# Transformer block: decayed linear attention plus gated feed-forward with ternary weights

A Trainium2 kernel in Tile, and a series of changes to it. Each change is traced through the code, then its result is given.

The kernel walks through 8 blocks of 512 tokens, 48 steps each; in every step it issues a piece of the feed-forward, a piece of each running `att_half`, and whatever `later` and `place` have put down for that step. Values that need more than fp16 are kept as a high and a low fp16 part, and the PE sums their products in the PSUM pools `ps_f` (4 banks), `ps_a` (3) and `ps_s` (1). Block 0 converts the weights while it computes, block 1 uses the down weights directly and reads the gate and up weights back from the DRAM tile `gu_d`, the sums for `up_seven` are formed in blocks 1 and 2, and later blocks reload all weights from the DRAM tiles `gu_d` and `wd_d`. Tile inserts the waits and hands out the slots of each tag; from the end of step 44 on, `in_order` keeps the Vector, Scalar, GpSimd and Sync queues in written order, and `T.matmul` keeps the PE in program order.

## The inputs

The reference program's inputs, by name, type and shape:

~~~text
L0_attn_x: float32 [4, 1024, 512]
L0_attn_qkv_w: float32 [1536, 512]
L0_attn_qkv_norm_w: float32 [512]
L0_attn_proj_w: float32 [512, 512]
L0_attn_proj_norm_w: float32 [512]
L0_attn_norm_w: float32 [512]
L0_attn_s: float32 [16]
L0_ffn_w_gate: float32 [2048, 512]
L0_ffn_w_up: float32 [2048, 512]
L0_ffn_w_down: float32 [512, 2048]
~~~

## The kernel

This version passes the check below. Parts that the changes do not touch are left out, as marked.

~~~python
import math
from contextlib import ExitStack, contextmanager
import concourse.bass as bass
import concourse.tile as tile
from concourse import bass_isa, mybir
from concourse.bass import ds, ts
from concourse.masks import make_identity
from concourse._compat import with_exitstack
F16 = mybir.dt.float16
F32 = mybir.dt.float32
I32 = mybir.dt.int32
AF = mybir.ActivationFunctionType
ALU = mybir.AluOpType
AX = mybir.AxisListType
P = 128
EXPMASK = 0x7F800000
RMS_EPS = 1.1920928955078125e-07
XS = 2.0**8
QS = 2.0**-4
SCS = 2.0**-20
STS = 2.0**-25
VS = 2.0**-11
@with_exitstack
def block_kernel(ctx, tc, x, qkv_w, qkv_nwT, proj_w, proj_nwT, proj_nw, norm_w, s, w_gu, w_down, out):
    nc = tc.nc
    B, N, C = x.shape
    HID = w_down.shape[0]
    H = s.shape[0]
    D = C // H
    CC = C // P
    NJ = HID // P
    HB = 512
    NB = B * N // HB
    NBB = N // HB
    UT = 256
    xf = x.rearrange("b n c -> (b n) c")
    of = out.rearrange("b n c -> (b n) c")
    const = ctx.enter_context(tc.tile_pool(name="const", bufs=1))
    dram = ctx.enter_context(tc.tile_pool(name="dram", bufs=1, space=bass.MemoryType.DRAM))
    wk = ctx.enter_context(tc.tile_pool(name="wk", bufs=2))
    ps_f = ctx.enter_context(tc.tile_pool(name="ps_f", bufs=4, space=bass.MemoryType.PSUM))
    ps_s = ctx.enter_context(tc.tile_pool(name="ps_s", bufs=1, space=bass.MemoryType.PSUM))
    ps_a = ctx.enter_context(tc.tile_pool(name="ps_a", bufs=3, space=bass.MemoryType.PSUM))
    uid = [0]
    def nm(base):
        uid[0] += 1
        return f"{base}_{uid[0]}"
    def ct(shape, dt, name):
        return const.tile(shape, dt, tag=name, name=name)
    def wt(shape, dt, tag, bufs=2):
        return wk.tile(shape, dt, tag=tag, name=nm(tag), bufs=bufs)
    def bank(pool, shape=(P, 512), dt=F32):
        t = {id(ps_f): "f", id(ps_s): "s", id(ps_a): "a"}[id(pool)]
        return pool.tile(list(shape), dt, tag=t, name=nm("ps" + t))
    V, A, G, SY = nc.vector, nc.scalar, nc.gpsimd, nc.sync
    queues = {e.engine: None for e in (V, A, G, SY)}
    traced = [0]
    def in_order(keep=True):
        new = nc.cur_bb.bb.instructions
        for i in new[traced[0] :]:
            if i.engine in queues:
                prev = queues[i.engine]
                if keep and prev is not None and prev is not i:
                    tc.add_manual_dep(
                        i,
                        prev.name,
                        mybir.DependencyInfo(mybir.DependencyClass.NoSync, mybir.DependencyReason.DATA),
                        reason="written order",
                    )
                queues[i.engine] = i
        traced[0] = len(new)
    FIRST, LOADS, LAST = range(3)
    due, now = ({}, {}, {}), [0]
    def later(steps, *fns, last=False):
        due[LAST if last else FIRST].setdefault(now[0] + steps, []).extend(fns)
    def run_due(part):
        for fn in due[part].pop(now[0], ()):
            fn()
    moved = {}
    def place(lo, hi, size, fn):
        at = min(range(lo, hi + 1), key=lambda t: sum(moved.get(t + i, 0) * w for i, w in ((-1, 1), (0, 2), (1, 1))))
        moved[at] = moved.get(at, 0) + size
        due[LOADS].setdefault(at, []).append(fn)
        return at
    class T:
        @staticmethod
        def matmul(*a, **k):
            tc.keep_in_program_order(nc.tensor.matmul(*a, **k))
        @staticmethod
        def transpose(*a, **k):
            tc.keep_in_program_order(nc.tensor.transpose(*a, **k))
    @contextmanager
    def after(inss):
        with ExitStack() as st:
            for i in inss:
                st.enter_context(tc.issue_after(i))
            yield
    def pow2floor(ap):
        V.tensor_scalar(ap.bitcast(I32), ap.bitcast(I32), EXPMASK, None, ALU.bitwise_and)
    def col_sums(q, k):
        t = bank(ps_a)
        T.matmul(t[:, :k], ones, q, start=True, stop=True)
        return t[:, :k]
# ... lines 104 to 108 left out
    gu_d = dram.tile([P, NJ // 2, 2, 8, 2, 2, P], F16, tag="gu_d", name="gu_d")
    wd_d = dram.tile([P, NJ // 2, 2, 2, C], F16, tag="wd_d", name="wd_d")
# ... lines 111 to 126 left out
    S = ct([D, H, D], F32, "S")
    Sst = ct([3 * D, H, D], F16, "Sst")
    asum = ct([P, 16], F32, "asum")
    def t32():
        return wt([P, 512], F32, "t32", 14)
    def t16():
        return wt([P, 512], F16, "t16", 11)
    def v3(t):
        return t.rearrange("p (c q) -> p c q", q=P)
    pin = []
    def query_minus_key():
        dif = t32()[:, :P]
        G.iota(dif, [[1, P]], base=0, channel_multiplier=-1, allow_small_or_imprecise_dtypes=True)
        return dif
# ... lines 141 to 158 left out
    def masks(quads):
        for qd in quads:
            G.tensor_tensor(
                mask[:, 4 * qd : 4 * qd + 4, :],
                mask[:, 4 * qd : 4 * qd + 4, :],
                causal.unsqueeze(1).to_broadcast([P, 4, P]),
                ALU.mult,
            )
    xin = {}
    def load_x(c):
        xt = t32()
        SY.dma_start(xt, xf[c * P : (c + 1) * P, :])
        return xt
    HOLD = {"qst": (4, 1), "kst": (4, 1), "qhl": (2, 1), "khl": (2, 1)}
    def load_rows(src, tags):
        got, r = [], 0
        for tag in tags:
            n, bufs = HOLD[tag]
            t = wt([P, n, C], F32, tag, bufs)
            SY.dma_start(t, src[r * P : (r + n) * P, :].rearrange("(n p) d -> p n d", p=P))
            got += [t[:, i, :] for i in range(n)]
            r += n
        return got
# ... lines 182 to 190 left out
    def load_norms():
        SY.dma_start(wts[:, 0, :], qkv_nwT)
        SY.dma_start(wts[:, 1, :], proj_nwT)
    def norm_sums():
        V.tensor_reduce(wmx, wts, AX.X, ALU.max, apply_absolute_value=True)
    def norm_tops():
        pt = bank(ps_a)
        for n in range(2):
            T.transpose(pt[:1, n * P : (n + 1) * P], wmx[:, n : n + 1], ident)
        V.tensor_reduce(top, pt[:1, : 2 * P].rearrange("p (a q) -> p a q", q=P), AX.X, ALU.max)
    def norm_scales():
        pb = bank(ps_a)
        T.matmul(pb[:, :2], ones[:1, :], top, start=True, stop=True)
        V.tensor_scalar(wmr, pb[:, :2], 1e-20, None, ALU.max)
        V.reciprocal(wmr, wmr)
        pow2floor(wmr)
        V.tensor_scalar(wmr, wmr, 2.0**10, None, ALU.mult)
        V.tensor_copy(ps_sc, wmr[:, 1:2])
        V.tensor_scalar(nwT, wts[:, 0, :], wmr[:, 0:1], 1.0 / XS, ALU.mult, ALU.mult)
# ... lines 210 to 227 left out
    def sumabs(k, src, dst):
        if k % 2 == 0:
            A.activation(junk, src, AF.Abs, accum_out=dst)
        else:
            V.tensor_reduce(dst, src, AX.X, ALU.add, apply_absolute_value=True)
    def tern_tile(src, sc, dst):
        neg = t16()
        V.tensor_scalar(neg, src, sc[:, 2:3], None, ALU.is_lt)
        V.scalar_tensor_tensor(dst, src, sc[:, 1:2], neg, ALU.is_gt, ALU.subtract)
# ... lines 237 to 257 left out
    def prep_proj_w(pw):
        yield from tern_scale(pw, 1.0 * C * C, 12)
        psc = tsc[12]
        V.reciprocal(spp, ps_sc)
        V.tensor_scalar(spp, spp, psc[:, 0:1], None, ALU.mult)
        yield
        for i in range(4):
            with after(pin):
                tern_tile(pw[i], psc, wpT[:, i, :])
            yield
    NG = NJ // 2
# ... lines 269 to 276 left out
    def wd_tile(hh, shape=(P, 2, 2, C)):
        return wt(list(shape), F16, *(("ghl", 8) if hh else ("wda", 4)))
    def raw_pair(g, kind):
        if kind == 2:
            return [t32(), t32()]
        if g == 0 and kind == 0 or g % 2:
            t = wt([P, 2, C], F32, *(("ghl", 8) if g else ("kn", 1)))
            return [t[:, 0, :], t[:, 1, :], t]
        return [t32() if g else wt([P, C], F32, "x16", 9) for _ in range(2)]
# ... lines 286 to 322 left out
    def inverse(dst, src, by):
        bits = 254 + round(math.log2(by)) << 23
        V.tensor_scalar(dst.bitcast(I32), src.bitcast(I32), -1.0, float(bits), ALU.mult, ALU.add)
    def raw_of(j, f):
        return gu_d[:, j // 2, :, ((0, 4), (7, 5))[j % 2][f]]
# ... lines 328 to 353 left out
    def half_scales(hh):
        gs = slice(hh * NG // 2, (hh + 1) * NG // 2)
        q = wt([P, NG // 2 + 1], F32, "gh2", 1)
        V.tensor_reduce(q[:, 0:1], cg[:, gs], AX.X, ALU.min)
        inverse(c2[:, hh : hh + 1], q[:, 0:1], 1 / XS)
        V.tensor_scalar(q[:, 1:], icg[:, gs], q[:, 0:1], XS, ALU.mult, ALU.mult)
        V.tensor_tensor(bsc[:, gs], bsc0[:, gs], q[:, 1:], ALU.mult)
# ... lines 361 to 398 left out
    def turned(src, dst):
        xn2 = wt([P, 2 * C], F16, "x16", 9).rearrange("p (n c) -> p n c", n=2)
        A.copy(xn2[:, 0, :], src)
        return (
            lambda: V.tensor_tensor(xn2[:, 1, :], src, xn2[:, 0, :], ALU.subtract),
            lambda: SY.dma_start_transpose(dst, xn2.rearrange("p n c -> p (n c)")),
        )
    def ln_plan(b, end):
# ... lines 407 to 411 left out
        lnst[b] = (rs, xts)
        def load(k):
            xts.append(load_x(4 * b + k))
        def stats(k):
            st = wt([P, 6], F32, "st")
            V.bn_stats(st, xts[k])
            V.bn_aggr(mv[:, k, :], st)
        def root(dst, square, src, eps):
            G.tensor_scalar(square, src, eps, None, ALU.add)
            G.tensor_tensor(dst, square, mhalf[:, :4], ALU.pow)
        def roots():
            root(rs[:, 0, :], rs[:, 0, :], mv[:, :, 1], 1e-5)
            G.tensor_scalar(rs[:, 4, :], rs[:, 0, :], XS, None, ALU.mult)
        def roots2():
            V.scalar_tensor_tensor(nb, mv[:, :, 0], -1.0, rs[:, 4, :], ALU.mult, ALU.mult)
            G.tensor_tensor(rs[:, 1, :], rs[:, 0, :], rs[:, 0, :], ALU.mult)
            G.tensor_tensor(rs[:, 1, :], rs[:, 1, :], mv[:, :, 1], ALU.mult)
            root(rs[:, 1, :], rs[:, 5, :], rs[:, 1, :], RMS_EPS)
            G.tensor_scalar(rs[:, 2, :], rs[:, 1, :], QS, None, ALU.mult)
            G.tensor_tensor(rs[:, 3, :], rs[:, 1, :], rs[:, 1, :], ALU.mult)
            G.tensor_scalar(rs[:, 3, :], rs[:, 3, :], QS * VS, None, ALU.mult)
        def scaled(k):
            A.activation(xts[k], xts[k], AF.Identity, bias=nb[:, k : k + 1], scale=rs[:, 4, k : k + 1])
        def sums(k):
            (b11, b21), (b12, b22) = ([xts[i][:, f * UT : (f + 1) * UT] for f in range(2)] for i in (k, k + 2))
            t12, t34 = ts_[k] = [t32() for _ in range(2)]
            def minus(*args):
                for dst, x, y in args:
                    G.tensor_tensor(dst, x, y, ALU.subtract)
            minus((t12[:, :UT], b12, b11), (t12[:, UT:], b22, t12[:, :UT]))
            later(1, lambda: minus((t34[:, :UT], b22, b12), (t34[:, UT:], b21, t12[:, UT:])), last=True)
        def split(n):
            src, k = plan[n]
            if n == 0:
                blk[b] = [wt([P, 2, CC, HB], F16, "xT", 1), None, rs]
                if b > 1:
                    blk[b] += [wd_tile(0, (P, 2, 2, 2, UT)) for _ in range(2)]
            cols = slice(k * P, (k + 1) * P)
            if src is None:
                turns[n] = turned(xts[k], blk[b][0][:, :, :, cols].rearrange("p n c t -> p (n c) t"))
            else:
                turns[n] = turned(ts_[k][src], blk[b][3 + src][:, :, :, :, cols].rearrange("p n i c t -> p (n i c) t"))
        turns, ts_ = {}, {}
        plan = [(None, k) for k in range(4)]
        if b > 1:
            plan[2:2] = [(src, k) for k in range(2) for src in range(2)]
        first, lo = b == 1, 0
        for k in range(4):
            e = now[0] + end - 21 + k
            if first:
                later(end - 13, lambda k=k: load(k))
            else:
                lo = place(max(lo, e - 6), e, 0.7, lambda k=k: load(k))
            later(end - (10 - k // 2 if first else 18 - k), lambda k=k: stats(k), last=True)
            later(end - (6 - k // 2 if first else 12 - k % 2), lambda k=k: scaled(k), last=True)
        for k in range(0 if first else 2):
            later(end - 8 + 2 * k, lambda k=k: sums(k), last=True)
        for n in range(len(plan)):
            at_ = end - (4, 4, 2, 2)[n] if first else end - 8 + n
            later(at_ - 1, lambda n=n: split(n), last=True)
            later(at_, lambda n=n: turns[n][0](), last=not first)
            later(at_ if first else at_ + 1, lambda n=n: turns[n][1]())
        later(end - (8 if first else 14), roots, last=True)
        later(end - (7 if first else 13), roots2, last=True)
    def make_h(b, half):
        xT = blk[b][0]
        hsl = slice(half * UT, (half + 1) * UT)
        h = wt([P, 2, CC, UT], F16, "h", 1)
        blk[b][1] = h
        th = [t32().rearrange("p (c t) -> p c t", c=2) for _ in range(2)]
        for cp in range(2):
            cs = slice(2 * cp, 2 * cp + 2)
            G.tensor_tensor(th[cp], xT[:, 0, cs, hsl], xT[:, 1, cs, hsl], ALU.add)
        def split(cp):
            for c in range(2 * cp, 2 * cp + 2):
                t, w = th[cp][:, c % 2, :], nwT[:, c : c + 1]
                A.activation(h[:, 0, c, :], t, AF.Copy, scale=w)
                later(int(b > 0), lambda c=c, t=t, w=w: low(c, t, w), last=True)
        def low(c, t, w):
            V.scalar_tensor_tensor(h[:, 1, c, :], t, w, h[:, 0, c, :], ALU.mult, ALU.subtract)
        for cp in range(2):
            later(2 + cp if b else 1, lambda cp=cp: split(cp), last=bool(b))
    def att_half(b, half):
        _, h, rs = blk[b][:3]
        hhi, hlo = h[:, 0], h[:, 1]
        g0 = b * 4 + half * 2
        qst = wt([P, 4, CC, UT], F16, "qst", 1)
        kst = wt([P, 4, CC, UT], F16, "kst", 1)
        qhl = wt([P, 2, CC, UT], F16, "qhl", 1)
        khl = wt([P, 2, CC, UT], F16, "khl", 1)
        qhi, qlo = qhl[:, 0], qhl[:, 1]
        khi, klo = khl[:, 0], khl[:, 1]
        kn = wt([P, 2, CC, 2, P], F16, "kn", 1)
        def spread(i, src, dst, sel):
            sd = dram.tile([P, 2 * CC * UT], F16, tag=f"sd{i}", name=nm("sd"), bufs=2)
            sv = sd.rearrange("(h d) f -> d h f", d=D)
            def store():
                SY.dma_start(sd, src.rearrange("p a c t -> p (a c t)"))
            def rows():
                for a in range(2):
                    SY.dma_start_transpose(
                        kn[:, a].rearrange("p c k q -> p (c k) q"), khl[:, a].rearrange("p c t -> p (c t)")
                    )
            def load():
                for g in range(3):
                    SY.dma_start(
                        dst[D * g : D * g + D].rearrange("p h c t -> p h (c t)"),
                        sv[:, :, sel[g] * CC * UT : (sel[g] + 1) * CC * UT],
                    )
            later(1, store, last=True)
            later(2, load)
            if i == 3:
                later(3, rows, last=True)
        for i in range(4):
            dhi, dlo = (qhi, qlo) if i < 2 else (khi, klo)
            pair = slice(2 * (i % 2), 2 * (i % 2) + 2)
            pq = bank(ps_a, (P, 2, UT))
            for n in range(2):
                w = slice((2 * i + n) * P, (2 * i + n + 1) * P)
                for c in range(CC):
                    T.matmul(pq[:, n, :], wqkT[:, c, w], hhi[:, c, :], start=(c == 0), stop=False)
                    T.matmul(pq[:, n, :], wqkT[:, c, w], hlo[:, c, :], start=False, stop=(c == CC - 1))
            A.activation(dhi[:, pair, :], pq, AF.Copy, scale=QS)
            later(
                1,
                lambda pq=pq, hi=dhi[:, pair, :], lo=dlo[:, pair, :]: V.scalar_tensor_tensor(
                    lo, pq, QS, hi, ALU.mult, ALU.subtract
                ),
            )
            if i % 2 == 1:
                spread(i, qhl if i == 1 else khl, qst if i == 1 else kst, (0, 1, 0) if i == 1 else (0, 0, 1))
            yield
        vs, vrs = [], []
        for k in range(2):
            pv = bank(ps_a)
            kk = half * 2 + k
            hs = slice(k * P, (k + 1) * P)
            for c in range(CC):
                T.matmul(pv, hhi[:, c, hs], wvT[:, c, :], start=(c == 0), stop=False)
                T.matmul(pv, hlo[:, c, hs], wvT[:, c, :], start=False, stop=(c == CC - 1))
            vhl = wt([P, 2 * C], F16, "x16", 9).rearrange("p (h a d) -> p h a d", a=2, d=D)
            pvh = pv.rearrange("p (h d) -> p h d", d=D)
            A.activation(vhl[:, :, 0, :], pvh, AF.Copy, scale=rs[:, 2, kk : kk + 1])
            def low(vhl=vhl, pvh=pvh, kk=kk):
                V.scalar_tensor_tensor(
                    vhl[:, :, 1, :], pvh, rs[:, 2, kk : kk + 1], vhl[:, :, 0, :], ALU.mult, ALU.subtract
                )
            later(1, low)
            vs.append(vhl)
            if (g0 + k) % (N // P) < N // P - 1:
                vr, vrh, vrl = t32(), t16(), t16()
                def decayed(vr=vr, pvh=pvh, kk=kk):
                    V.scalar_tensor_tensor(
                        vr.rearrange("p (h d) -> p h d", d=D), pvh, rs[:, 3, kk : kk + 1], lamrev, ALU.mult, ALU.mult
                    )
                def split(vr=vr, vrh=vrh, vrl=vrl):
                    A.copy(vrh, vr)
                    G.tensor_tensor(vrl, vr, vrh, ALU.subtract)
                later(1, decayed)
                later(2, split, last=True)
                vrs.append((vrh, vrl))
            else:
                vrs.append(None)
            yield
        ek = wt([P, 2], F32, "ek")
        later(2, lambda: G.tensor_scalar(ek, rs[:, 5, half * 2 : half * 2 + 2], ekap, 1e36, ALU.mult, ALU.min), last=True)
        class Chunk:
            pass
        cs = []
        for k in range(2):
            u = Chunk()
# ... lines 583 to 592 left out
        def scores(u, qd):
            pss = bank(ps_s, (P, 4, P))
            for hq in range(4):
                T.matmul(pss[:, hq, :], kst[: 3 * D, hq, qd, u.tsl], qst[: 3 * D, hq, qd, u.tsl], start=True, stop=True)
            sm = v3(t32())
            V.scalar_tensor_tensor(sm, pss, u.rk, mask[:, 4 * qd : 4 * qd + 4, :], ALU.mult, ALU.mult)
            smh, sml = u.sm[qd] = v3(t16()), v3(t16())
            def split():
                A.copy(smh, sm)
                G.tensor_tensor(sml, sm, smh, ALU.subtract)
            later(1, split)
        def intra(u, qd):
            if qd == 0:
                u.o = t32()
            if qd % 2 == 0:
                u.pa = bank(ps_a, (P, 8, 2, D))
            smh, sml = u.sm.pop(qd)
            for hq in range(4):
                h = 4 * qd + hq
                pa = u.pa[:, h % 8].rearrange("p a d -> p (a d)")
                T.matmul(pa, smh[:, hq, :], u.vhl[:, h].rearrange("p a d -> p (a d)"), start=True, stop=False)
                T.matmul(pa[:, :D], sml[:, hq, :], u.vhl[:, h, 0, :], start=False, stop=True)
            if qd % 2:
                pa, oh = u.pa, u.o.rearrange("p (h d) -> p h d", d=D)[:, 4 * qd - 4 : 4 * qd + 4, :]
                if u.first:
                    A.copy(oh, pa[:, :, 1, :])
                else:
                    oc = u.oc.rearrange("p (h d) -> p h d", d=D)[:, 4 * qd - 4 : 4 * qd + 4, :]
                    later(1, lambda: V.tensor_tensor(oh, pa[:, :, 1, :], oc, ALU.add))
                later(1, lambda: V.tensor_tensor(oh, pa[:, :, 0, :], oh, ALU.add))
        def cross(u):
            if u.first:
                return
            px = bank(ps_a, (P, H, D))
            for h in range(H):
                T.matmul(px[:, h, :], qst[: 3 * D, h % 4, h // 4, u.tsl], Sst[:, h, :], start=True, stop=True)
            u.oc = t32()
            V.tensor_tensor(u.oc.rearrange("p (h d) -> p h d", d=D), px, lamt, ALU.mult)
        def state(u):
            pkv = bank(ps_a, (P, CC, P))
            for c in range(CC):
                ch = slice(c * P, (c + 1) * P)
                kh, kl = u.kn[:, 0, c, :], u.kn[:, 1, c, :]
                vh, vl = (v[:, ch] for v in u.vr)
                T.matmul(pkv[:, c, :], kh, vh, start=True, stop=False)
                T.matmul(pkv[:, c, :], kh, vl, start=False, stop=False)
                T.matmul(pkv[:, c, :], kl, vh, start=False, stop=True)
            for hq in range(4):
                dg = pkv[32 * hq : 32 * hq + 32, :, 32 * hq : 32 * hq + 32]
                Sq = S.rearrange("p (q r) d -> p q r d", r=4)[:, :, hq, :]
                if u.first:
                    V.tensor_copy(Sq, dg)
                else:
                    V.tensor_tensor(Sq, Sq, dg, ALU.add)
            def split():
                A.activation(Sst[:D], S, AF.Copy, scale=STS / VS)
                A.activation(Sst[D : 2 * D], S, AF.Copy, scale=STS / VS)
            def low():
                V.scalar_tensor_tensor(Sst[2 * D :], S, STS / VS, Sst[:D], ALU.mult, ALU.subtract)
            later(1, split, last=True)
            later(2, low, last=True)
            later(4, lambda: G.tensor_tensor(S, S, lamT, ALU.mult))
        def norms(u):
            o = u.o
            sq = wt([P, 3], F32, "sq")
            o2 = u.o3 = t32()
            f = sq[:, 2:3]
            def weighed():
                G.tensor_tensor(o2, o, nw_bc, ALU.mult)
            def squares():
                A.activation(junk, o, AF.Square, scale=(RMS_EPS / C) ** 0.5, accum_out=sq[:, 0:1])
                A.activation(junk, o2, AF.Square, scale=(1.0 / C) ** 0.5, accum_out=sq[:, 1:2])
            def root():
                G.tensor_tensor(f, sq[:, 0:1], u.ek, ALU.add)
                G.tensor_tensor(f, f, sq[:, 1:2], ALU.add)
                G.tensor_tensor(f, f, mhalf[:, :1], ALU.pow)
            def scaled():
                V.scalar_tensor_tensor(u.o3, o2, f, pnw_bc, ALU.mult, ALU.mult)
            for i, fn in enumerate((weighed, squares, root, scaled)):
                later(1 + i, fn, last=True)
            if u.g < B * N // P - 2:
                on = wt([P, 2 * C], F16, "x16", 9).rearrange("p (a c) -> p a c", a=2)
                oT = wt([P, 2 * C], F16, "x16", 9).rearrange("p (a c t) -> p a c t", a=2, t=P)
                u.oh, u.ol = oT[:, 0], oT[:, 1]
                def split():
                    A.copy(on[:, 0, :], u.o3)
                    G.tensor_tensor(on[:, 1, :], u.o3, on[:, 0, :], ALU.subtract)
                def over():
                    SY.dma_start_transpose(
                        oT.rearrange("p a c t -> p (a c) t"), on.rearrange("p a c -> p (a c)")
                    )
                later(5, split, last=True)
                later(6, over, last=True)
        def turn(u):
            if u.g < B * N // P - 2:
                return
            pt = bank(ps_a, (P, CC, P))
            for c in range(CC):
                T.transpose(pt[:, c, :], u.o3[:, c * P : (c + 1) * P], ident)
            u.oh, u.ol = v3(t16()), v3(t16())
            A.copy(u.oh, pt)
            V.tensor_tensor(u.ol, pt, u.oh, ALU.subtract)
        def proj(u):
            pp = bank(ps_a)
            for c in range(CC):
                T.matmul(pp, u.oh[:, c, :], wpT[:, c, :], start=(c == 0), stop=False)
                T.matmul(pp, u.ol[:, c, :], wpT[:, c, :], start=False, stop=(c == CC - 1))
            later(1, lambda: add_acc(u.g, pp, spp))
        u0, u1 = cs
        order = [(u, qd) for qd in range(4) for u in cs]
        yield
        yield
        for i in range(len(order) + 4):
            if i >= 4:
                intra(*order[i - 4])
            if i < len(order):
                scores(*order[i])
            if i in (0, 5):
                cross(cs[i // 5])
            if i in (2, 10) and not cs[i // 8].last:
                state(cs[i // 8])
            if i >= 10:
                norms(cs[i - 10])
            yield
        for i in range(4):
            yield
        turn(u0)
        yield
# ... lines 721 to 728 left out
    def ffn_up(b, j, gu, bs, done):
        xT = blk[b][0]
        xhi, xlo = xT[:, 0], xT[:, 1]
        for kind in range(2):
# ... lines 733 to 738 left out
            if kind == 0:
                sl = t32()
                pa = A.activation(sl, pm, AF.Silu, scale=ug[:, j // 2 : j // 2 + 1])
            else:
                gf = t32()
                pv = V.scalar_tensor_tensor(gf, pm, bs[:, j // 2 : j // 2 + 1], sl, ALU.mult, ALU.mult)
                pin[:] = [pa.ins, pv.ins]
                done(j, gf)
                if b or j >= NJ - 4:
                    later(1, lambda: load_next(NJ * b + j + 4))
            yield
    def load_next(q):
        if q < 2 * NJ:
            gus[q] = gu = wt([P, 2, 2, 2, 2, P], F16, "gu", 4)
            for f in range(2):
                SY.dma_start(gu[:, :, f], raw_of(q % NJ, f))
            return
        q, part = divmod(q - 2 * NJ, 3)
        if q < (NB - 2) * NG:
            load_part(q, part, wt([P, 4, 2, 2, P], F16, "gu", 4))
    def load_part(q, part, w):
        n, kind = slice(*((0, 4) if part < 2 else (4, 7))), int(part in (1, 2))
        parts7[q, part] = w
        SY.dma_start(w[:, : n.stop - n.start], gu_d[:, q % NG, kind, n])
    def load_last(q):
        if q < (NB - 2) * NG:
            load_part(q, 3, wd_tile(0, (P, 4, 2, 2, P)))
    parts7 = {}
    gus = {}
    def plain(gts, late=NJ):
        def done(j, gf):
            if j % 2 == 0:
                gts.append(wt([P, 2, 2, HB], F16, "ghl", 8))
            ghl = gts[-1][:, :, j % 2]
            A.copy(ghl[:, 0, :], gf)
            r = (V if j > late else G).tensor_tensor(ghl[:, 1, :], gf, ghl[:, 0, :], ALU.subtract)
            if j == 0:
                lg[0] = r.ins
        return done
    def up_seven(b, g, gts):
        q = (b - 2) * NG + g
        xT, T12, T34 = blk[b][0], *blk[b][3:]
# ... lines 781 to 794 left out
        def room(kind):
            if kind:
                t = wt([P, 4, UT], F32, "ghl", 8)
                return (t[:, 0], t[:, 3]), t[:, 1:3], t
            c, d = (t32().rearrange("p (a t) -> p a t", a=2) for _ in range(2))
            return (c[:, 0], c[:, 1]), d, None
        def plus(kind, dst, src, y):
            if kind:
                V.scalar_tensor_tensor(dst, src, by, y, ALU.mult, ALU.add)
            else:
                V.tensor_tensor(dst, src, y, ALU.add)
        of_gate, by = ug[:, g : g + 1], bsc[:, g : g + 1]
        us = []
        for kind in range(2):
# ... lines 809 to 817 left out
            else:
                A.copy(u2, pa[:, 0])
            def sums(kind=kind, pa=pa, pb=pb, u2=u2, c22=c22):
                plus(kind, u2, pa[:, 1], u2)
                plus(kind, c22, pb[:, 1], u2)
                plus(kind, c22, pb[:, 0], c22)
# ... lines 824 to 829 left out
        for kind in range(2):
            w = parts7.pop((q, 3 - kind))
            pa, pb, c11, c22, c_, whole = us[kind]
            for i, dst in enumerate((pa[:, 0], pb[:, 1], pb[:, 0])):
                prod(dst, w[:, i], x3[i])
            def sums(kind=kind, pb=pb, u2=c11, c_=c_):
                plus(kind, c_, pb, u2.unsqueeze(1).to_broadcast([P, 2, UT]))
            if kind == 0:
# ... lines 838 to 844 left out
            else:
# ... lines 846 to 854 left out
                hi, lo = (ghl[:, i].rearrange("p r (h t) -> p (r h) t", h=2) for i in range(2))
                def low(whole=whole):
                    for f in (slice(0, 2), slice(2, 4)):
                        G.tensor_tensor(lo[:, f], whole[:, f], hi[:, f], ALU.subtract)
# ... lines 859 to 861 left out
    def up_sums(i):
        g, kind = divmod(i, 2)
        w, ts_ = [], []
        o = om[:, g, kind : kind + 1]
        def load():
            for r in range(2):
                w.append(t32())
                SY.dma_start(w[r], w_gu[2 * g + r, kind])
        def sums():
            (a11, a12), (a21, a22) = ([t[:, f * UT : (f + 1) * UT] for f in range(2)] for t in w)
            for dst, a, b, op in (
                (a22, a21, a22, ALU.add),
                (a21, a11, a21, ALU.subtract),
                (a11, a22, a11, ALU.subtract),
                (a12, a12, a11, ALU.subtract),
            ):
                G.tensor_tensor(dst, a, b, op)
        def split(r):
            t = wt([P, 2 * C], F16, "x16", 9).rearrange("p (f n q) -> p f n q", f=2, n=2)
            wr = w[r].rearrange("p (f q) -> p f q", f=2)
            A.activation(t[:, :, 0, :], wr, AF.Copy, scale=o)
            later(
                1, lambda: V.scalar_tensor_tensor(t[:, :, 1, :], wr, o, t[:, :, 0, :], ALU.mult, ALU.subtract), last=True
            )
            ts_.append(t)
        def store(r):
            for f, n in enumerate(((1, 6), (2, 3))[r]):
                SY.dma_start(
                    gu_d[:, g, kind, n].rearrange("p n c q -> p (n c q)"),
                    ts_[r][:, f].rearrange("p n q -> p (n q)"),
                )
        load()
        later(2, sums, last=True)
        for r in range(2):
            later(3 + r, lambda r=r: split(r), last=True)
            later(5 + r, lambda r=r: store(r))
    def ffn_down(b, hh, gts, c):
        pd = [None] * 4
        for n, t in enumerate(gts):
            g = hh * NG // 2 + n
            w = wd[g] if b == 1 else wdn.pop((b, g))
            for k in range(4):
                tsl = slice(k * P, (k + 1) * P)
                if n == 0:
                    pd[k] = bank(ps_f)
                for r in range(2):
                    gh, gl = (t[:, i, r, tsl] for i in range(2))
                    end = n == len(gts) - 1 and r == 1
                    T.matmul(pd[k], gh, w[:, r, 0, :], start=(n + r == 0), stop=False)
                    T.matmul(pd[k], gh, w[:, r, 1, :], start=False, stop=False)
                    T.matmul(pd[k], gl, w[:, r, 0, :], start=False, stop=end)
                if end:
                    later(1, lambda k=k: add_acc(b * 4 + k, pd[k], c))
                if k % 2:
                    yield
    wdn = {}
    def load_down(b, g):
        wdn[b, g] = w = wd_tile(1)
        SY.dma_start(w, wd_d[:, g])
    def ffn_down0(b, k, g0, gts, c):
        tsl = slice(k * P, (k + 1) * P)
        pd = bank(ps_f)
        for n in range(2 * len(gts)):
            gh, gl = (gts[n // 2][:, i, n % 2, tsl] for i in range(2))
            w = wd[g0 + n // 2][:, n % 2]
            T.matmul(pd, gh, w[:, 0, :], start=(n == 0), stop=False)
            T.matmul(pd, gh, w[:, 1, :], start=False, stop=False)
            T.matmul(pd, gl, w[:, 0, :], start=False, stop=(n == 2 * len(gts) - 1))
            if n % 4 == 3:
                if n == 2 * len(gts) - 1:
                    add_acc(b * 4 + k, pd, c)
                yield
        if len(gts) % 2:
            add_acc(b * 4 + k, pd, c)
    def acc_of(g):
        return acc[g // 2][:, g % 2, :]
    def add_acc(g, ps, c):
        V.scalar_tensor_tensor(acc_of(g), ps, c, acc_of(g), ALU.mult, ALU.add)
        done_part(g)
    def done_part(g):
        parts[g] -= 1
        if parts[g] == 0:
            a = acc_of(g)
            later(1, lambda: SY.dma_start(of[g * P : (g + 1) * P, :], a), last=True)
    def load_acc(b, k):
        g = 4 * b + 2 * k
        acc[g // 2] = wt([P, 2, C], F32, "acc", 3)
        SY.dma_start(acc[g // 2], xf[g * P : (g + 2) * P, :].rearrange("(n p) c -> p n c", p=P))
        parts[g] = parts[g + 1] = 1 + (2 if b else NG)
    def ffn(b):
        for hh in range(2):
            gts = []
            if b == 1:
                js = range(hh * NJ // 2, (hh + 1) * NJ // 2)
                done = plain(gts, js[-4])
                for j in js:
                    yield from ffn_up(b, j, gus.pop(NJ * b + j), bsc, done)
            else:
                for g in range(hh * NG // 2, (hh + 1) * NG // 2):
                    yield from up_seven(b, g, gts)
            yield from ffn_down(b, hh, gts, c2[:, hh : hh + 1])
    def ffn0():
        prev = None
        def down(ks):
            g, gts = prev
            for k in ks:
                for _ in ffn_down0(0, k, g, gts, icg[:, g : g + 1]):
                    pass
        for g in range(NG):
            nxt = g + 1 < NG
            gts = []
            for r in range(2):
                j = 2 * g + r
                for n, _ in enumerate(ffn_up(0, j, gu0.pop(j), bsc0, plain(gts))):
                    stage(6 * g + 3 * r + n)
                    yield
                if g == 0 and r == 0:
                    load_acc(0, 0)
                    load_acc(0, 1)
                stage(6 * g + 3 * r + 2)
                if prev is not None and nxt:
                    down((2 * r, 2 * r + 1))
                    yield
            if not nxt:
                down((0, 1))
                yield
                down((2, 3))
                yield
            prev = (g, gts)
        down((0, 1))
        yield
        down((2, 3))
        yield
    def stage(i):
# ... lines 996 to 1003 left out
        for lead, f in zip(LEAD, (load_group, group_sums, group_scale, conv0, conv1)):
            g, m = divmod(i + lead, 6)
            if m == 0 and 0 < g < NG:
                f(g)
    def conv0(g):
        group_conv(g, 0)
    def conv1(g):
        group_conv(g, 1)
    LEAD = (16, 8, 5, 4, 2)
# ... lines 1013 to 1029 left out
    def prep():
        with after(lg):
            masks((2, 3))
        qw = load_rows(qkv_w, ("qst", "kst", "qhl", "khl"))
        yield from prep_qkv_w(qw)
    def prep_proj():
        pw = [t32() for _ in range(4)]
        for r in range(4):
            SY.dma_start(pw[r], proj_w[r * P : (r + 1) * P, :])
        for _ in range(4):
            yield
        yield from prep_proj_w(pw)
    TS = 48
    t0 = [TS * b for b in range(NB)]
    at = [round(36 + 22 * n) for n in range(2 * NB - 2)]
    at += [t0[-1] + 4, t0[-1] + 18]
    mh = {max(t0[b], at[2 * b - 1] + 6) if b else at[0] - 3: (b, 0) for b in range(NB)}
    mh.update({at[2 * b] + (4 if b else 7): (b, 1) for b in range(NB)})
    halves = []
    for n in at:
        for i, size in ((2, 1.3), (3, 2.0), (4, 1.3), (5, 2.0), (6, 4.0), (24, 2.0), (25, 2.0)):
            moved[n + i] = moved.get(n + i, 0) + size
    sums_at = [t0[1] + 6 + 3 * i if i < 10 else t0[2] + 1 + 4 * (i - 10) for i in range(2 * NG)]
    for n in sums_at:
        for i, size in ((0, 1.3), (5, 0.7), (6, 0.7)):
            moved[n + i] = moved.get(n + i, 0) + size
    for b in range(1, NB):
        for i in range(TS):
            if i % 24 < 16:
                moved[t0[b] + i] = moved.get(t0[b] + i, 0) + (0.7 if b == 1 else 1.1)
        for i in range(1, 9):
            moved[t0[b] - i] = moved.get(t0[b] - i, 0) + 2.0
    for b in range(1, NB):
        for k in range(2):
            lo = max(at[max(2 * b - 3 + k, 0)] + 32, t0[1] + 2)
            place(min(lo, t0[b] + 20), t0[b] + 20, 1.3, lambda b=b, k=k: load_acc(b, k))
        for g in range(NG):
            hh, n = divmod(g, NG // 2)
            if b == 1:
                place(t0[1] + 1 + 3 * g, t0[1] + 16 + 3 * g, 1.3, lambda g=g: SY.dma_start(wd_d[:, g], wd[g]))
            else:
                s0 = t0[b] + 24 * hh
                lo, hi = ((9, 11), (12, 13), (15, 15), (18, 18))[n]
                place(s0 + lo, s0 + hi, 1.3, lambda b=b, g=g: load_down(b, g))
    due[LOADS].setdefault(54, []).append(lambda: SY.dma_start(nw_bc, norm_w.partition_broadcast(P)))
    for q in range(2):
        due[LOADS].setdefault(t0[2] - 8 + q, []).append(lambda q=q: load_last(q))
    side, side2 = prep(), prep_proj()
    t = 0
    for b in range(NB):
        if b + 1 < NB:
            ln_plan(b + 1, TS)
        for i, _ in enumerate(ffn(b) if b else ffn0()):
            for _ in range(int(0.8 * t) - int(0.8 * (t - 1))):
                next(side, 1)
            if 44 <= t < 59:
                next(side2, 1)
            if t in mh:
                make_h(*mh[t])
            for n, tn in enumerate(at):
                if tn == t:
                    halves.append(att_half(n // 2, n % 2))
            run_due(LAST)
            for hf in list(halves):
                if next(hf, 1) == 1:
                    halves.remove(hf)
            t += 1
            now[0] = t
            if t == 6 * NG - 6:
                SY.dma_start(pnw_bc, proj_nw.partition_broadcast(P))
                V.tensor_scalar(pnw_bc, pnw_bc, ps_sc, None, ALU.mult)
            if b == 0 and i == TS - 1:
                with after(pin):
                    half_scales(0)
                    half_scales(1)
            if b == 0 and i == 44:
                in_order(keep=False)
            if t in sums_at:
                up_sums(sums_at.index(t))
            run_due(FIRST)
            run_due(LOADS)
            if b or i > 44:
                in_order()
    while halves or any(due):
        for hf in list(halves):
            if next(hf, 1) == 1:
                halves.remove(hf)
        run_due(LAST)
        now[0] += 1
        run_due(FIRST)
        in_order()
_OUTS = [((4, 1024, 512), "float32")]
def _layout(inputs):
    import numpy as _np
    i = {k.removeprefix("L0_"): _np.asarray(v) for k, v in inputs.items()}
    C = i["attn_x"].shape[-1]
    CC = C // P
    gu = _np.stack([i["ffn_w_gate"], i["ffn_w_up"]])
    return {
# ... lines 1129 to 1133 left out
        "proj_nw": i["attn_proj_norm_w"],
        "norm_w": i["attn_norm_w"],
        "s": i["attn_s"],
        "w_gu": gu.reshape(2, -1, P, CC, P).transpose(1, 0, 4, 3, 2).reshape(-1, 2, P, C),
        "w_down": i["ffn_w_down"].T,
    }
def kernel(**inputs):
    import numpy as _np
    import concourse.bacc as _bacc
    import concourse.tile as _tile
    from concourse import mybir as _mybir
    from concourse.bass_utils import run_bass_kernel_spmd as _run
    nc = _bacc.Bacc("TRN2", target_bir_lowering=False, num_devices=1)
    arrays, args = {}, []
    for name, a in _layout(inputs).items():
        a = _np.ascontiguousarray(a)
        arrays[f"in_{name}_dram"] = a
        args.append(nc.dram_tensor(f"in_{name}_dram", a.shape, _mybir.dt.from_np(a.dtype), kind="ExternalInput").ap())
    for i, (shape, dtype) in enumerate(_OUTS):
        dt = _mybir.dt.from_np(_np.dtype(dtype))
        args.append(nc.dram_tensor(f"out_{i}_dram", shape, dt, kind="ExternalOutput").ap())
# ... lines 1155 to 1160 left out
~~~

## The check

Each version is built for the chip and then run in the instruction-level simulator with its race detector on. The run must end, and the outputs must be finite and agree with the reference within bounds. A version can fail by a data race (a PSUM bank conflict among them), a semaphore race, a deadlock, NaN or inf, wrong values, a read of memory that it has not written, or a refusal by the build. The simulator fills memory that was never written with NaN and refuses most reads of bytes that still belong to an earlier tile. Tile gives a tile its slot at its first write; tiles of one tag take their slots in the order in which the code first writes them, while other ready work may be reordered; a deadlock over slots is found when the kernel is built.

## Change 1, to the kernel above

This one passes the check and is taken as given; a later change starts from it.

~~~diff
--- before.py
+++ after.py
@@ -435,11 +435,13 @@
         def sums(k):
             (b11, b21), (b12, b22) = ([xts[i][:, f * UT : (f + 1) * UT] for f in range(2)] for i in (k, k + 2))
             t12, t34 = ts_[k] = [t32() for _ in range(2)]
-            def minus(*args):
-                for dst, x, y in args:
-                    G.tensor_tensor(dst, x, y, ALU.subtract)
-            minus((t12[:, :UT], b12, b11), (t12[:, UT:], b22, t12[:, :UT]))
-            later(1, lambda: minus((t34[:, :UT], b22, b12), (t34[:, UT:], b21, t12[:, UT:])), last=True)
+            for dst, x, y in (
+                (t12[:, :UT], b12, b11),
+                (t12[:, UT:], b22, t12[:, :UT]),
+                (t34[:, :UT], b22, b12),
+                (t34[:, UT:], b21, t12[:, UT:]),
+            ):
+                G.tensor_tensor(dst, x, y, ALU.subtract)
         def split(n):
             src, k = plan[n]
             if n == 0:
@@ -465,9 +467,9 @@
             later(end - (10 - k // 2 if first else 18 - k), lambda k=k: stats(k), last=True)
             later(end - (6 - k // 2 if first else 12 - k % 2), lambda k=k: scaled(k), last=True)
         for k in range(0 if first else 2):
-            later(end - 8 + 2 * k, lambda k=k: sums(k), last=True)
+            later(end - 9 + 2 * k, lambda k=k: sums(k), last=True)
         for n in range(len(plan)):
-            at_ = end - (4, 4, 2, 2)[n] if first else end - 8 + n
+            at_ = end - (4, 4, 2, 2)[n] if first else end - 9 + n
             later(at_ - 1, lambda n=n: split(n), last=True)
             later(at_, lambda n=n: turns[n][0](), last=not first)
             later(at_ if first else at_ + 1, lambda n=n: turns[n][1]())
@@ -502,25 +504,18 @@
         qhi, qlo = qhl[:, 0], qhl[:, 1]
         khi, klo = khl[:, 0], khl[:, 1]
         kn = wt([P, 2, CC, 2, P], F16, "kn", 1)
-        def spread(i, src, dst, sel):
-            sd = dram.tile([P, 2 * CC * UT], F16, tag=f"sd{i}", name=nm("sd"), bufs=2)
-            sv = sd.rearrange("(h d) f -> d h f", d=D)
-            def store():
-                SY.dma_start(sd, src.rearrange("p a c t -> p (a c t)"))
+        def spread(src, dst, sel, then=None):
+            def move():
+                for g in range(3):
+                    for hq in range(4):
+                        SY.dma_start(dst[D * g : D * g + D, hq], src[D * hq : D * hq + D, sel[g]])
             def rows():
                 for a in range(2):
                     SY.dma_start_transpose(
                         kn[:, a].rearrange("p c k q -> p (c k) q"), khl[:, a].rearrange("p c t -> p (c t)")
                     )
-            def load():
-                for g in range(3):
-                    SY.dma_start(
-                        dst[D * g : D * g + D].rearrange("p h c t -> p h (c t)"),
-                        sv[:, :, sel[g] * CC * UT : (sel[g] + 1) * CC * UT],
-                    )
-            later(1, store, last=True)
-            later(2, load)
-            if i == 3:
+            later(2, move)
+            if src is khl:
                 later(3, rows, last=True)
         for i in range(4):
             dhi, dlo = (qhi, qlo) if i < 2 else (khi, klo)
@@ -539,7 +534,7 @@
                 ),
             )
             if i % 2 == 1:
-                spread(i, qhl if i == 1 else khl, qst if i == 1 else kst, (0, 1, 0) if i == 1 else (0, 0, 1))
+                spread(*((qhl, qst, (0, 1, 0)) if i == 1 else (khl, kst, (0, 0, 1))))
             yield
         vs, vrs = [], []
         for k in range(2):
@@ -641,14 +636,14 @@
                 dg = pkv[32 * hq : 32 * hq + 32, :, 32 * hq : 32 * hq + 32]
                 Sq = S.rearrange("p (q r) d -> p q r d", r=4)[:, :, hq, :]
                 if u.first:
-                    V.tensor_copy(Sq, dg)
+                    V.tensor_scalar(Sq, dg, STS / VS, None, ALU.mult)
                 else:
-                    V.tensor_tensor(Sq, Sq, dg, ALU.add)
+                    V.scalar_tensor_tensor(Sq, dg, STS / VS, Sq, ALU.mult, ALU.add)
             def split():
-                A.activation(Sst[:D], S, AF.Copy, scale=STS / VS)
-                A.activation(Sst[D : 2 * D], S, AF.Copy, scale=STS / VS)
+                A.copy(Sst[:D], S)
+                A.copy(Sst[D : 2 * D], S)
             def low():
-                V.scalar_tensor_tensor(Sst[2 * D :], S, STS / VS, Sst[:D], ALU.mult, ALU.subtract)
+                G.tensor_tensor(Sst[2 * D :], S, Sst[:D], ALU.subtract)
             later(1, split, last=True)
             later(2, low, last=True)
             later(4, lambda: G.tensor_tensor(S, S, lamT, ALU.mult))
@@ -1044,12 +1039,12 @@
     at = [round(36 + 22 * n) for n in range(2 * NB - 2)]
     at += [t0[-1] + 4, t0[-1] + 18]
     mh = {max(t0[b], at[2 * b - 1] + 6) if b else at[0] - 3: (b, 0) for b in range(NB)}
-    mh.update({at[2 * b] + (4 if b else 7): (b, 1) for b in range(NB)})
+    mh.update({at[2 * b] + (5 if b else 7): (b, 1) for b in range(NB)})
     halves = []
     for n in at:
-        for i, size in ((2, 1.3), (3, 2.0), (4, 1.3), (5, 2.0), (6, 4.0), (24, 2.0), (25, 2.0)):
+        for i, size in ((3, 2.0), (5, 2.0), (6, 4.0), (24, 2.0), (25, 2.0)):
             moved[n + i] = moved.get(n + i, 0) + size
-    sums_at = [t0[1] + 6 + 3 * i if i < 10 else t0[2] + 1 + 4 * (i - 10) for i in range(2 * NG)]
+    sums_at = [t0[1] + 6 + 3 * i if i < 11 else t0[2] + 1 + 4 * (i - 11) for i in range(2 * NG)]
     for n in sums_at:
         for i, size in ((0, 1.3), (5, 0.7), (6, 0.7)):
             moved[n + i] = moved.get(n + i, 0) + size
@@ -1102,13 +1097,12 @@
                 with after(pin):
                     half_scales(0)
                     half_scales(1)
-            if b == 0 and i == 44:
                 in_order(keep=False)
             if t in sums_at:
                 up_sums(sums_at.index(t))
             run_due(FIRST)
             run_due(LOADS)
-            if b or i > 44:
+            if b or i == TS - 1:
                 in_order()
     while halves or any(due):
         for hf in list(halves):
~~~

## Change 2, to the kernel above

~~~diff
--- before.py
+++ after.py
@@ -905,7 +905,7 @@
                 if n == 0:
                     pd[k] = bank(ps_f)
                 for r in range(2):
-                    gh, gl = (t[:, i, r, tsl] for i in range(2))
+                    gh, gl = (t[:, r, i, tsl] for i in range(2))
                     end = n == len(gts) - 1 and r == 1
                     T.matmul(pd[k], gh, w[:, r, 0, :], start=(n + r == 0), stop=False)
                     T.matmul(pd[k], gh, w[:, r, 1, :], start=False, stop=False)
@@ -922,7 +922,7 @@
         tsl = slice(k * P, (k + 1) * P)
         pd = bank(ps_f)
         for n in range(2 * len(gts)):
-            gh, gl = (gts[n // 2][:, i, n % 2, tsl] for i in range(2))
+            gh, gl = (gts[n // 2][:, n % 2, i, tsl] for i in range(2))
             w = wd[g0 + n // 2][:, n % 2]
             T.matmul(pd, gh, w[:, 0, :], start=(n == 0), stop=False)
             T.matmul(pd, gh, w[:, 1, :], start=False, stop=False)
@@ -942,7 +942,7 @@
         parts[g] -= 1
         if parts[g] == 0:
             a = acc_of(g)
-            later(1, lambda: SY.dma_start(of[g * P : (g + 1) * P, :], a), last=True)
+            later(1, lambda: SY.dma_start(of[g * P : (g + 1) * P, :], a))
     def load_acc(b, k):
         g = 4 * b + 2 * k
         acc[g // 2] = wt([P, 2, C], F32, "acc", 3)
~~~

The change exchanges the two middle indices with which `ffn_down` and `ffn_down0` read the `ghl` tiles, and issues the output store in the `FIRST` part of its step. Two things are to be checked: whether the new indices select the hi/lo part and row as `plain` and `up_seven` write them, and whether each store still follows the last `add_acc` on its tile and is run before the loops end.

`plain` allocates `[P, 2, 2, HB]` and takes `gts[-1][:, :, j % 2]`; in that view `ghl[:, 0, :]` is the high part and `ghl[:, 1, :]` the remainder. So the first middle axis is hi/lo and the second is the row. `up_seven` agrees: `ghl[:, i]` yields `hi, lo`, each still holding axis `r`.

The new read is `t[:, r, i, tsl]`. For `r` = 0, `gh` is the high part of row 0, but `gl` is the high part of row 1, and it is multiplied by `w[:, r, 0, :]`, the weights of row 0. For `r` = 1, `gh` and `gl` are the two small remainders, multiplied by row 1's weights. Row 1's main product is never formed, and a wrong one of full size is added. `ffn_down0` repeats this with `n % 2`. Both slices have the same shape, so nothing refuses the build.

The store still comes after the last `add_acc`, because `done_part` schedules it only when `parts[g]` reaches 0, and the closing loop runs `FIRST` until `due` is empty. The orders hold, yet every row of the output gets a wrong feed-forward term.

Verdict: it gives wrong values.

Result: the version gave wrong values.

~~~text
output 0 (4, 1024, 512): relative error 1.130e-01 (under 2e-2 is asked for); farthest at (0, 677, 383): 0.24568045139312744 for 1.5587188005447388
~~~

## Change 3, on top of change 1

~~~diff
--- before.py
+++ after.py
@@ -488,9 +488,7 @@
             for c in range(2 * cp, 2 * cp + 2):
                 t, w = th[cp][:, c % 2, :], nwT[:, c : c + 1]
                 A.activation(h[:, 0, c, :], t, AF.Copy, scale=w)
-                later(int(b > 0), lambda c=c, t=t, w=w: low(c, t, w), last=True)
-        def low(c, t, w):
-            V.scalar_tensor_tensor(h[:, 1, c, :], t, w, h[:, 0, c, :], ALU.mult, ALU.subtract)
+                V.scalar_tensor_tensor(h[:, 1, c, :], t, w, h[:, 0, c, :], ALU.mult, ALU.subtract)
         for cp in range(2):
             later(2 + cp if b else 1, lambda cp=cp: split(cp), last=bool(b))
     def att_half(b, half):
~~~

The change removes `low` from `make_h` and issues the subtraction for the low half of `h` in `split`, directly after the activation that writes the high half. Two things are to be checked: whether each subtraction reads a high half of `h` already written by the activation, and whether the Vector queue, held at that subtraction for the single `h` slot, blocks nothing that the slot's release needs.

In `split`, each of the two values of `c` first issues `A.activation(h[:, 0, c, :], t, AF.Copy, scale=w)` and then the Vector operation that takes the same `h[:, 0, c, :]` as its second input. Tile records the write and makes the later reader wait for it across the engines. The other input `t` is a slice of `th[cp]`, added up on GpSimd when `make_h` was called. Each subtraction therefore reads a finished high half.

`h` has one slot, so the activation, and the Vector queue behind it, wait for the older `h`. Its readers are the `pq` and `pv` matmuls in the first six steps of an `att_half`, through `at[n]`+5. For a second half `make_h` is called at `at[2 * b] + 5` and `split` runs at +7 and +8; for a first half it runs no earlier than `at[2 * b - 1]`+8. In block 0 the second call is at 43 and the reads end at 41.

Those matmuls need `ps_a` banks, emptied by Scalar copies in the same step and by Vector reads issued with `later(1`, all by the end of +5. They stand in front of the subtraction, so the release needs nothing behind it.

Verdict: it passes the check.

Result: the version passed the check.

## Change 4, on top of change 3

~~~diff
--- before.py
+++ after.py
@@ -634,14 +634,14 @@
                 dg = pkv[32 * hq : 32 * hq + 32, :, 32 * hq : 32 * hq + 32]
                 Sq = S.rearrange("p (q r) d -> p q r d", r=4)[:, :, hq, :]
                 if u.first:
-                    V.tensor_scalar(Sq, dg, STS / VS, None, ALU.mult)
+                    V.tensor_copy(Sq, dg)
                 else:
-                    V.scalar_tensor_tensor(Sq, dg, STS / VS, Sq, ALU.mult, ALU.add)
+                    V.tensor_tensor(Sq, Sq, dg, ALU.add)
             def split():
-                A.copy(Sst[:D], S)
-                A.copy(Sst[D : 2 * D], S)
+                A.activation(Sst[:D], S, AF.Copy, scale=STS / VS)
+                A.activation(Sst[D : 2 * D], S, AF.Copy, scale=STS / VS)
             def low():
-                G.tensor_tensor(Sst[2 * D :], S, Sst[:D], ALU.subtract)
+                V.scalar_tensor_tensor(Sst[2 * D :], S, STS / VS, Sst[:D], ALU.mult, ALU.subtract)
             later(1, split, last=True)
             later(2, low, last=True)
             later(4, lambda: G.tensor_tensor(S, S, lamT, ALU.mult))
~~~

The change keeps `S` unscaled again and applies `STS / VS` where `Sst` is made, with the low part computed on the Vector engine. Two things are to be checked: whether the factor `STS / VS` enters each of the three parts of `Sst` exactly once for first and later chunks, and whether `low` reads `S` and `Sst[:D]` after `split` and before `S` is multiplied by `lamT`.

For a first chunk `V.tensor_copy(Sq, dg)` stores the product without a factor, and for a later one `V.tensor_tensor(Sq, Sq, dg, ALU.add)` adds it without a factor; `lamT` multiplies `S` alike in both forms. `split` then writes `Sst[:D]` and `Sst[D : 2 * D]` with `scale=STS / VS`, which is 2**-14. `low` forms `S` times `STS / VS` minus `Sst[:D]`. Each of the three parts carries the factor once.

`state` runs at `i` = 2 and 10. `split` is due in the `LAST` part one step on, `low` two steps on, and `later(4` runs the `lamT` product at the end of the third step on: 3, 4, end of 5, and 11, 12, end of 13. The second chunk's `cross` at `i` = 5 follows `low`. The next half starts at least 14 steps later, so its first `cross` falls on step 22 of this half or later, after `low` on step 20.

`low` on the Vector engine allocates no tile, so no slot order changes. Its inputs `S` and `Sst[:D]` both start at partition 0, the one quadrant that the Trainium skill's page "VectorE: DVE Perf Modes" asks of two SBUF inputs.

Verdict: it passes the check.

Result: the version passed the check.

## Change 5, to the kernel above

~~~diff
--- before.py
+++ after.py
@@ -922,7 +922,7 @@
         tsl = slice(k * P, (k + 1) * P)
         pd = bank(ps_f)
         for n in range(2 * len(gts)):
-            gh, gl = (gts[n // 2][:, i, n % 2, tsl] for i in range(2))
+            gh, gl = (gts[n // 2][:, n % 2, i, tsl] for i in range(2))
             w = wd[g0 + n // 2][:, n % 2]
             T.matmul(pd, gh, w[:, 0, :], start=(n == 0), stop=False)
             T.matmul(pd, gh, w[:, 1, :], start=False, stop=False)
@@ -942,7 +942,7 @@
         parts[g] -= 1
         if parts[g] == 0:
             a = acc_of(g)
-            later(1, lambda: SY.dma_start(of[g * P : (g + 1) * P, :], a), last=True)
+            later(1, lambda: SY.dma_start(of[g * P : (g + 1) * P, :], a))
     def load_acc(b, k):
         g = 4 * b + 2 * k
         acc[g // 2] = wt([P, 2, C], F32, "acc", 3)
@@ -1036,15 +1036,15 @@
         pw = [t32() for _ in range(4)]
         for r in range(4):
             SY.dma_start(pw[r], proj_w[r * P : (r + 1) * P, :])
-        for _ in range(4):
-            yield
+        yield
+        yield
         yield from prep_proj_w(pw)
     TS = 48
     t0 = [TS * b for b in range(NB)]
     at = [round(36 + 22 * n) for n in range(2 * NB - 2)]
     at += [t0[-1] + 4, t0[-1] + 18]
     mh = {max(t0[b], at[2 * b - 1] + 6) if b else at[0] - 3: (b, 0) for b in range(NB)}
-    mh.update({at[2 * b] + (4 if b else 7): (b, 1) for b in range(NB)})
+    mh.update({at[2 * b] + (5 if b else 7): (b, 1) for b in range(NB)})
     halves = []
     for n in at:
         for i, size in ((2, 1.3), (3, 2.0), (4, 1.3), (5, 2.0), (6, 4.0), (24, 2.0), (25, 2.0)):
~~~

The change exchanges two indices with which `ffn_down0` reads the `ghl` tiles, issues output stores in the `FIRST` part, drops two yields from `prep_proj`, and delays most second-half `make_h` calls a step. Two things are to be checked: whether the new indices select the hi/lo part and row as `plain` writes them, and whether the delayed `make_h` completes `h` before the `att_half` that reads it.

In `plain` a gate tile is `[P, 2, 2, HB]`; `gts[-1][:, :, j % 2]` fixes the second middle axis as the row, and index 0 or 1 of the first is the high part or the remainder. In `ffn0` each group has one such tile, so `ffn_down0` runs `n` = 0 and 1.

`gts[n // 2][:, n % 2, i, tsl]` reads the axes the other way round. For `n` = 0, `gh` is row 0's high part and `gl` is row 1's high part, which meets row 0's weights `w[:, 0, :]`. For `n` = 1, row 1's weights meet only the two remainders. Half of each group's main product is lost and a false one added, for all eight groups of block 0. Shapes match, so the build accepts it.

The delayed `make_h` runs at `at[2 * b] + 5`, its `split` at +7 and +8, `low` at +8 and +9. The earlier `h` is last read at +5, and the next `att_half` starts at +22, or +14 in the last block, so `h` is complete there. Stores still follow `parts[g]` reaching 0. The first 512 tokens come out wrong.

Verdict: it gives wrong values.

Result: the version gave wrong values.

~~~text
output 0 (4, 1024, 512): relative error 4.473e-02 (under 2e-2 is asked for); farthest at (0, 505, 474): 0.8610584735870361 for 1.9120008945465088
~~~
